# A change to a kernel

A Trainium2 kernel in raw Bass. Each change is traced through the code before it is run; then its result is given, and at the end why.

## The inputs

From the reference program:

~~~python
kernel_name = 'mk_seq_postln_d1_jaxref_r4_3dbb13'
~~~

The reference program's inputs, by name, type and shape:

~~~text
L0_attn_u: float32 [2, 2048, 256]
L0_attn_in_proj_w: float32 [256, 1288]
L0_attn_conv_weight: float32 [768, 1, 4]
L0_attn_conv_bias: float32 [768]
L0_attn_dt_bias: float32 [8]
L0_attn_A_log: float32 [8]
L0_attn_D_param: float32 [8]
L0_attn_norm_weight: float32 [512]
L0_attn_out_proj_w: float32 [512, 256]
L0_ffn_Wr: float32 [256, 8]
L0_ffn_W1: float32 [8, 256, 1024]
L0_ffn_b1: float32 [8, 1024]
L0_ffn_W2: float32 [8, 1024, 256]
L0_ffn_b2: float32 [8, 256]
~~~

## The kernel

This version passes the check below. Parts that the changes do not touch are left out, as marked.

~~~python
from contextlib import ExitStack
import numpy as np
import concourse.bass as bass
from concourse import mybir
ALU = mybir.AluOpType
ACT = mybir.ActivationFunctionType
AX = mybir.AxisListType.X
F32 = mybir.dt.float32
I32 = mybir.dt.int32
F32R = mybir.dt.float32r
HI_BITS = -(1 << 12)
P = 128
NB, L, D = 2, 2048, 256
DI, NS, NH, HD = 512, 128, 8, 64
TAPS = 4
NPROJ = 2 * DI + 2 * NS + NH
XT_TILES = (DI + 2 * NS) // P
XD_TILES = DI // P
NE, FF = 8, 1024
EPS = 1e-5
T = NB * L
NC = T // P
BLOCKS = T // P + NE - 1
LATE = 3
KD, KF, KI = D // P, FF // P, DI // P
M_ID, M_LE, M_GT, M_LT = range(4)
N_MASKS = 4
CW = N_MASKS * P + BLOCKS + NE + NC + P
ARENA = 50900
FILLS = 7
CONV = (TAPS - 1) * XT_TILES
SP_STEPS = 19
PARTS = [(0, NC // 2 - NB), (NC // 2 - NB, NC)]
ROUTE_ONEHOT = 8
def constants():
    k, m = np.arange(P)[:, None], np.arange(P)[None, :]
    masks = [k == m, k <= m, k > m, k < m]
    c, rest = np.zeros((P, CW), np.float32), N_MASKS * P
    for n, mask in enumerate(masks):
        c[:, n * P:(n + 1) * P] = mask
    c[:, rest:rest + BLOCKS] = np.arange(BLOCKS)
    c[:, rest + BLOCKS:rest + BLOCKS + NE] = NE - np.arange(NE)
    chunk = np.arange(NC)
    c[:, rest + BLOCKS + NE:CW - P] = (chunk % NB) * L + (chunk // NB) * P + k + 1
    c[:, CW - P:] = np.arange(P)
    return c
def wait(eng, sem, n):
    if not isinstance(n, int) or n > 0:
        eng.wait_ge(sem, n)
def settled(eng, turns):
    eng.sem_inc(turns, 1)
def edge(eng, sem, c, n):
    if isinstance(c, int):
        wait(eng, sem, n)
def on(c):
    return not isinstance(c, int) or 0 <= c < NC
def mamba_steps(eng, step, first):
    peeled, lag = 8, 6
    for t in range(first, peeled):
        step(t, t % 2)
    with eng.Fori(peeled // 2, NC // 2 - 1) as j:
        for par in range(2):
            step(2 * j + par, par)
    for t in range(NC - 2, NC + lag):
        step(t, t % 2)
def pre_steps(eng, pair_step, part_step):
    quads = NC // NB // 4
    for pair in range(4):
        pair_step(pair, pair, 0)
    for part in range(2):
        with eng.Fori(max(1, part * quads // 2), (part + 1) * quads // 2) as q:
            for r in range(4):
                pair_step(4 * q + r, r, part)
        part_step(part)
def block_steps(eng, step, first, last, before=None):
    for i in range(first, 8):
        step(i, i % 4, None)
    tail = (BLOCKS - 2) // 4 * 4
    with eng.Fori(2, tail // 4) as j:
        held = before(j) if before else None
        for r in range(4):
            step(4 * j + r, r, held)
    for i in range(tail, last):
        step(i, i % 4, None)
def build(nc, u, in_proj_w, conv_w, conv_b, dt_bias, a_log, d_param, norm_w, out_proj_w,
          wr, w1, b1, w2, b2, consts, out):
    x1_rows = nc.dram_tensor("x1_rows", [T + 1, D], F32, kind="Internal").ap()
    ctx = ExitStack()
    with ctx:
        wsize = KD * FF + KF * D
        wtotal = NE * wsize
        arena = ctx.enter_context(nc.sbuf_tensor("arena", [P, ARENA], F32))
        one_pass = ctx.enter_context(nc.sbuf_tensor("one_pass", [P, 2 * NH * P + P], F32R))
# ... lines 94 to 96 left out
        def carve(*shape):
            n = int(np.prod(shape))
            v = arena[:, at[0]:at[0] + n]
            at[0] += n
            if len(shape) == 2:
                v = v.rearrange("p (a b) -> p a b", a=shape[0])
            elif len(shape) == 3:
                v = v.rearrange("p (a b c) -> p a b c", a=shape[0], b=shape[1])
            return v
        w1_sb = arena[:, 0:NE * KD * FF].rearrange("p (e k f) -> p e k f", e=NE, k=KD)
        w2_sb = arena[:, NE * KD * FF:wtotal].rearrange("p (e k d) -> p e k d", e=NE, k=KF)
        at[0] = wtotal
        cst = carve(CW)
        masks = cst[:, 0:N_MASKS * P].rearrange("p (n m) -> p n m", n=N_MASKS)
        ident = masks[:, M_ID, :]
        iota_blk = cst[:, N_MASKS * P:N_MASKS * P + BLOCKS]
        prio = cst[:, N_MASKS * P + BLOCKS:N_MASKS * P + BLOCKS + NE]
        ids1 = cst[:, N_MASKS * P + BLOCKS + NE:CW - P]
        iota_slot = cst[:, CW - P:CW]
        ones = carve(P)
        half_neg = carve(2)
        logits = carve(NC, NE)
        wr_sb = carve(KD, NE)
        zrow = carve(D)
        persistent_end = at[0]
        b1_rep = carve(NE, FF)
        b2_rep = carve(NE, D)
        idx_f = carve(BLOCKS)
        idx_z = carve(BLOCKS)
        idx_i = carve(BLOCKS).bitcast(I32)
        prob_blk = carve(BLOCKS)
        eb_f = carve(BLOCKS)
        eb_i = carve(BLOCKS).bitcast(I32)
        idx_col = [carve(1).bitcast(I32) for _ in range(4)]
        idx_out = [carve(1).bitcast(I32) for _ in range(4)]
        temp_start = at[0]
        xg = [carve(D) for _ in range(4)]
        yo = [carve(D) for _ in range(4)]
        xgT = [carve(KD, P) for _ in range(2)]
        hp = [carve(FF) for _ in range(2)]
        hT = carve(KF, P)
        st2 = [carve(6) for _ in range(2)]
        mv2 = [carve(2) for _ in range(2)]
        rstd2 = [carve(2) for _ in range(2)]
        assert at[0] <= ARENA
        at[0] = temp_start
        lt = carve(NC, NE)
        ex = carve(NC, NE)
        onehot = carve(NC, NE)
        pref = [carve(NC, NE) for _ in range(2)]
        small = carve(16, NC)
        GT = 4
        oh_slot = [carve(GT, P) for _ in range(2)]
# ... lines 150 to 209 left out
        bank = [ctx.enter_context(nc.psum_tensor(f"bank{n}", [P, 512], F32)) for n in range(8)]
        def sem(name):
            return ctx.enter_context(nc.semaphore(name))
# ... lines 213 to 215 left out
        s_early = sem("early_experts_loaded")
        s_late = sem("late_experts_loaded")
        s_zrow = sem("zero_row_stored")
        s_fill = sem("fills_done")
# ... lines 220 to 233 left out
        s_ures = [sem(f"u_res_loaded{n}") for n in range(2)]
        s_x1st = [sem(f"x1_stored{n}") for n in range(2)]
        q_table = sem("table_touched")
        q_ut, q_ute = sem("u_and_x1_transposed"), sem("uT_and_x1T_ready")
# ... lines 238 to 242 left out
        q_ub, q_seg, q_exp, q_m = sem("a_mask_ready"), sem("segment_sums"), sem("decay_ready"), sem("m_ready")
        q_xdt, q_xdd, q_xd = sem("xdt_ready"), sem("xdd_ready"), sem("xD_ready")
        q_y, q_yv, q_sq = sem("y_products"), sem("y_steps"), sem("y_squared")
        q_st, q_sd, q_s = sem("state_product"), sem("state_decayed"), sem("state_updated")
        q_rms, q_yt, q_yte = sem("rms_steps"), sem("y_transposed"), sem("yT_ready")
        q_op, q_r, q_rstd, q_x1 = sem("out_product"), sem("residual_steps"), sem("rstd_steps"), sem("x1_ready")
        q_lg, q_lge = sem("logit_product"), sem("logits_ready")
        s_rv, s_rx, s_rp, s_ohs, s_inv = (sem("route_steps"), sem("route_exp"), sem("route_products"),
                                          sem("onehots_ready"), sem("slots_product"))
        s_route = sem("routing_done")
        g_idx, g_x = sem("gather_index_ready"), [sem(f"rows_gathered{n}") for n in range(4)]
        g_xt, g_xte = sem("xg_transposed"), sem("xgT_ready")
        g_w1, g_hb, g_h = sem("w1_product"), sem("h_biased"), sem("h_ready")
        g_ht, g_hte, g_w2 = sem("h_transposed"), sem("hT_ready"), sem("w2_product")
        g_r, g_rs, g_y = sem("block_residual_steps"), sem("block_rstd_steps"), sem("block_rows_ready")
        g_oidx, g_out = sem("scatter_index_ready"), [sem(f"rows_scattered{n}") for n in range(4)]
        def chunk_rows(c, par):
            return (c - par) * (P // 2) + par * L
        def heads(all_chunks, c, n=HD):
            return (all_chunks[:, bass.ds(c, 1), :].rearrange("p o h -> p (o h)").unsqueeze(2)
                    .broadcast_to([P, NH, n]))
        block = ctx.enter_context(nc.Block())
        @block.sync
        def _(sp):
            in_proj = in_proj_w.rearrange("(k p) n -> p k n", p=P)
            sp.dma_start(w_in[:, :, NPROJ - NH:], in_proj[:, :, NPROJ - NH:]).then_inc(s_param, 16)
            sp.dma_start(cst, consts).then_inc(s_const, 16)
            sp.dma_start(dtb_row, dt_bias.partition_broadcast(P)).then_inc(s_param, 16)
            sp.dma_start(negA, a_log.partition_broadcast(P)).then_inc(s_param, 16)
            def load_pair(pair, r, part):
                wait(sp, s_pre_t, pair - 3)
                sp.dma_start(pre_u[r], u[:, bass.ds(pair * P, P), :].rearrange("b p d -> p b d")).then_inc(s_pre_u[r], 16)
            pre_steps(sp, load_pair, lambda part: None)
            sp.dma_start(w_in[:, :, 0:NPROJ - NH], in_proj[:, :, 0:NPROJ - NH]).then_inc(s_param2, 16)
            sp.dma_start(w_out[:, :, :], out_proj_w.rearrange("(k p) n -> p k n", p=P)).then_inc(s_param2, 16)
            sp.dma_start(nw_col, norm_w).then_inc(s_param2, 16)
            sp.dma_start(cw_sb[:, :, :], conv_w).then_inc(s_param2, 16)
            sp.dma_start(cb_sb, conv_b).then_inc(s_param2, 16)
            sp.dma_start(d_row, d_param.partition_broadcast(P)).then_inc(s_param2, 16)
            sp.dma_start(wr_sb[:, :, :], wr.rearrange("(k p) e -> p k e", p=P)).then_inc(s_param2, 16)
            sp.wait_ge(s_fill, 1)
            sp.dma_start(x1_rows[T:T + 1, :], zrow[0:1, :]).then_inc(s_zrow, 16)
            def step(t, par):
                if on(t - 5):
                    wait(sp, q_x1, t - 4)
                    settled(sp, s_sp_turns)
                    sp.dma_start(x1_rows[bass.ds(chunk_rows(t - 5, 1 - par), P), :], u_res[1 - par]
                                 ).then_inc(s_x1st[1 - par], 16)
                if on(t + 2):
                    wait(sp, q_ut, t + 1)
                    c = t + 2
                    sp.dma_start(u_in[par], u[par, bass.ds((c - par) * (P // 2), P), :]).then_inc(s_uin[par], 16)
                c, p = t - 3, 1 - par
                if on(c):
                    if not isinstance(t, int) or t >= 5:
                        wait(sp, q_ut, t + 2)
                    wait(sp, s_x1st[p], 8 * (c - 2 - p) + 16)
                    settled(sp, s_sp_turns)
                    sp.dma_start(u_res[p], u[p, bass.ds((c - p) * (P // 2), P), :]).then_inc(s_ures[p], 16)
            mamba_steps(sp, step, -2)
            sp.wait_ge(q_lge, NC)
            sp.wait_ge(q_s, NC)
            sp.wait_ge(q_x1, NC)
            sp.wait_ge(q_sq, NC)
            for e in range(NE - LATE, NE):
                sp.dma_start(w1_sb[:, e, :, :], w1[e].rearrange("(k p) f -> p k f", p=P)).then_inc(s_late, 16)
                sp.dma_start(w2_sb[:, e, :, :], w2[e].rearrange("(k p) d -> p k d", p=P)).then_inc(s_late, 16)
            sp.dma_start(b1_rep[:, :, :].rearrange("p e f -> p (e f)"),
                         b1.rearrange("e f -> (e f)").partition_broadcast(P)).then_inc(s_late, 16)
            sp.dma_start(b2_rep[:, :, :].rearrange("p e f -> p (e f)"),
                         b2.rearrange("e f -> (e f)").partition_broadcast(P)).then_inc(s_late, 16)
        @block.gpsimd
        def _(pool):
            pool.memset(zrow, 0.0).then_inc(s_fill, 1)
            pool.memset(ones, 1.0).then_inc(s_fill, 1)
            pool.memset(half_neg, -0.5).then_inc(s_fill, 1)
            pool.memset(state[0][:, :, :], 0.0).then_inc(s_fill, 1)
            pool.memset(state[1][:, :, :], 0.0).then_inc(s_fill, 1)
            for par in range(2):
                pool.memset(xbc[par][:, :, 0:TAPS - 1], 0.0).then_inc(s_fill, 1)
            pool.wait_ge(s_fill, FILLS)
# ... lines 324 to 328 left out
            def step(t, par):
# ... lines 330 to 357 left out
                if on(c):
                    wait(pool, q_r, 3 * c + 3)
                    wait(pool, q_x1, c - 1)
                    settled(pool, s_pool_turns)
                    pool.tensor_scalar(rstd[:, p:p + 1], mv[p][:, 1:2], EPS, None, ALU.add).then_inc(q_rstd, 1)
                    wait(pool, q_rstd, 2 * c + 1)
                    pool.tensor_tensor(rstd[:, p:p + 1], rstd[:, p:p + 1], half_neg[:, 0:1], ALU.pow
# ... lines 365 to 368 left out
            for par in range(2):
                pool.wait_ge(s_x1st[par], 16 * NC // 2)
            limit_in, limit_out = T, T - 1
            def bstep(i, r, held):
                ok = lambda k: not isinstance(k, int) or 0 <= k < BLOCKS
                if ok(i + 2):
                    c, q = i + 2, (r + 2) % 4
                    wait(pool, g_y, c - 3)
                    pool.tensor_copy(idx_col[q], idx_i[:, bass.ds(c, 1)]).then_inc(g_idx, 1)
                    wait(pool, g_idx, c + 1)
                    settled(pool, s_pool_turns)
                    pool.indirect_dma_start(xg[q], None, x1_rows[:, :],
                                            bass.IndirectOffsetOnAxis(ap=idx_col[q], axis=0),
                                            bounds_check=limit_in, oob_is_err=False).then_inc(g_x[q], 16)
                if ok(i - 1):
                    c, q = i - 1, (r - 1) % 4
                    p = (r - 1) % 2
                    wait(pool, g_r, 4 * c + 4)
                    wait(pool, g_y, c - 1)
                    settled(pool, s_pool_turns)
                    pool.tensor_scalar(rstd2[p][:, 0:1], mv2[p][:, 1:2], EPS, None, ALU.add).then_inc(g_rs, 1)
                    wait(pool, g_rs, 2 * c + 1)
                    pool.tensor_tensor(rstd2[p][:, 1:2], rstd2[p][:, 0:1], half_neg[:, 0:1], ALU.pow
                                       ).then_inc(g_rs, 1)
                if ok(i - 2):
                    c, q = i - 2, (r - 2) % 4
                    wait(pool, g_out[q], 4 * (c - q))
                    pool.tensor_copy(idx_out[q], idx_i[:, bass.ds(c, 1)]).then_inc(g_oidx, 1)
                    wait(pool, g_oidx, c + 1)
                    wait(pool, g_y, c + 1)
                    settled(pool, s_pool_turns)
                    pool.indirect_dma_start(out, bass.IndirectOffsetOnAxis(ap=idx_out[q], axis=0), yo[q], None,
                                            bounds_check=limit_out, oob_is_err=False).then_inc(g_out[q], 16)
# ... lines 402 to 405 left out
        def _(pe):
            pe.wait_ge(s_const, 16)
            pe.wait_ge(s_param, 48)
            def transposes(pair, r):
                pe.wait_ge(s_pre_u[r], 4 * (pair - r) + 16)
                wait(pe, s_pre_ev, pair - 1)
                for b in range(NB):
                    for k in range(KD):
                        mm = pe.transpose(bank[r % 2][:, (b * KD + k) * P:(b * KD + k + 1) * P],
                                          pre_u[r][:, b, k * P:(k + 1) * P], ident)
                mm.then_inc(s_pre_t, 1)
            def products(pair, r, part):
                pe.wait_ge(s_pre_ev, pair + 1)
                for b in range(NB):
                    for k in range(KD):
                        mm = pe.matmul(bank[(2, 6)[part]][:, bass.ds(pair * (NB * NH) + b * NH, NH)],
                                       pre_uT[r % 2][:, b * KD + k, :], w_in[:, k, NPROJ - NH:NPROJ],
                                       start=(k == 0), stop=(k == KD - 1))
                mm.then_inc(s_pre_dt, 1)
            def pre_pair(pair, r, part):
                transposes(pair, r)
                if not isinstance(pair, int) or pair > 0:
                    products(pair - 1, (r - 1) % 4, part)
            def pre_part(part):
                if part == 1:
                    products(NC // NB - 1, 3, part)
            pre_steps(pe, pre_pair, pre_part)
            def turn(c, behind):
                return min(c + behind, NC) if isinstance(c, int) else c + behind
            def u_and_x1(t, par):
                if on(t + 1) or on(t - 5):
# ... lines 437 to 448 left out
                    mm.then_inc(q_ut, 1)
            def channels(t, par):
                c, p = t, par
                if on(c):
                    wait(pe, q_ute, c + 1)
                    wait(pe, q_tap, c)
                    for m in range(XT_TILES):
                        lo = DI + m * P
                        for k in range(KD):
                            mm = pe.matmul(bank[m // 3][:, (m % 3) * P:(m % 3 + 1) * P], w_in[:, k, lo:lo + P],
                                           uT[p][:, k, :], start=(k == 0), stop=(k == KD - 1))
                    mm.then_inc(q_inx, 1)
# ... lines 461 to 474 left out
            def step(t, par):
# ... lines 476 to 534 left out
                if on(c):
# ... lines 536 to 539 left out
                    for k in range(KI):
                        mm = pe.transpose(bank[2][:, k * P:(k + 1) * P], yf[:, k * P:(k + 1) * P], ident)
                    mm.then_inc(q_yt, 1)
                c, p = t - 2, par
# ... lines 544 to 554 left out
            pe.matmul(bank[1][:, 0:NC * NE], ones, flat(onehot), start=True, stop=True).then_inc(s_rp, 1)
            for g in range(NC // GT):
                pe.wait_ge(s_ohs, 3 + g + 1)
                for c in range(GT * g, GT * g + GT):
                    mm = pe.matmul(bank[2][:, 0:2 * BLOCKS], oh_slot[g % 2][:, c % GT, :], oh_blk[:, :, c, :],
                                   start=(c == 0), stop=(c == NC - 1))
                mm.then_inc(s_inv, 1)
            pe.wait_ge(s_route, 1)
            pe.wait_ge(s_early, 32 * (NE - LATE))
            pe.wait_ge(s_late, 32 * LATE + 32)
            def experts(j):
                return [pe.value_load(eb_i[0:1, bass.ds(4 * j + r, 1)], min_val=0, max_val=NE - 1)
                        for r in range(-1, 4)]
            def bstep(i, r, held):
                ok = lambda k: not isinstance(k, int) or 0 <= k < BLOCKS
                def expert(k, n):
                    if held is not None:
                        return held[n + 1]
                    return pe.value_load(eb_i[0:1, k:k + 1], min_val=0, max_val=NE - 1)
                if ok(i + 1):
                    c, q, p = i + 1, (r + 1) % 4, (r + 1) % 2
                    wait(pe, g_x[q], 4 * (c - q) + 16)
                    wait(pe, g_xte, c)
                    for k in range(KD):
                        mm = pe.transpose(bank[0][:, k * P:(k + 1) * P], xg[q][:, k * P:(k + 1) * P], ident)
                    mm.then_inc(g_xt, 1)
                if ok(i - 1):
                    c, p = i - 1, (r - 1) % 2
                    wait(pe, g_h, 2 * c + 2)
                    wait(pe, g_hte, 2 * c)
                    for k in range(KF):
                        mm = pe.transpose(bank[3 + k // 4][:, (k % 4) * P:(k % 4 + 1) * P],
                                          hp[p][:, k * P:(k + 1) * P], ident)
                    mm.then_inc(g_ht, 1)
                if ok(i):
                    c, p = i, r % 2
                    wait(pe, g_xte, c + 1)
                    wait(pe, g_hb, 2 * (c - 1))
                    e = expert(c, r)
                    for n in range(2):
                        for k in range(KD):
                            mm = pe.matmul(bank[(1, 6)[p] + n][:, :], xgT[p][:, k, :],
                                           w1_sb[:, bass.ds(e, 1), k, n * 512:(n + 1) * 512]
                                           .rearrange("p o f -> p (o f)"), start=(k == 0), stop=(k == KD - 1))
                        mm.then_inc(g_w1, 1)
                if ok(i - 1):
                    c, p = i - 1, (r - 1) % 2
                    wait(pe, g_hte, 2 * c + 2)
                    wait(pe, g_r, 4 * (c - 1) + 1)
                    e = expert(c, r - 1)
                    for k in range(KF):
                        mm = pe.matmul(bank[5][:, 0:D], hT[:, k, :], w2_sb[:, bass.ds(e, 1), k, :]
                                       .rearrange("p o d -> p (o d)"), start=(k == 0), stop=(k == KF - 1))
                    mm.then_inc(g_w2, 1)
            block_steps(pe, bstep, -1, BLOCKS + 1, experts)
        @block.scalar
        def _(act):
            act.wait_ge(s_param, 48)
            act.activation(negA, negA, ACT.Exp).then_inc(s_negA, 1)
            def pre_pair(pair, r, part):
                act.wait_ge(s_pre_t, pair + 1)
                wait(act, s_pre_dt, pair - 1)
                act.copy(pre_uT[r % 2].rearrange("p k t -> p (k t)"), bank[r % 2][:, :]).then_inc(s_pre_ev, 1)
            def pre_part(part):
                lo, hi = PARTS[part]
                act.wait_ge(s_sp, 1 + SP_STEPS * part + 2)
                act.activation(dta[:, lo:hi, :], dta[:, lo:hi, :], ACT.Exp, scale=-1.0).then_inc(s_spx, 1)
            pre_steps(act, pre_pair, pre_part)
            act.wait_ge(q_ut, 1)
            act.copy(uT[0].rearrange("p k t -> p (k t)"), bank[0][:, 0:D]).then_inc(q_ute, 1)
            act.wait_ge(s_sums, 1)
            flat = lambda v: v.rearrange("p c h -> p (c h)")
# ... lines 627 to 631 left out
            def step(t, par):
                if isinstance(t, int) and t < NE - LATE:
                    act.dma_start(w1_sb[:, t, :, :], w1[t].rearrange("(k p) f -> p k f", p=P)).then_inc(s_early, 16)
                    act.dma_start(w2_sb[:, t, :, :], w2[t].rearrange("(k p) d -> p k d", p=P)).then_inc(s_early, 16)
                if on(t):
                    wait(act, q_table, t)
# ... lines 638 to 659 left out
                if on(c):
                    wait(act, q_xt, c + 1)
                    wait(act, q_xdt, c - 1)
                    wait(act, q_xd, c - 1)
                    act.copy(x_sb[p].rearrange("p h d -> p (h d)"), bank[4][:, :]).then_inc(q_xte, 1)
                    wait(act, q_bc, c + 1)
                    wait(act, q_st, c - 1)
                    wait(act, q_cbm, c + 1)
                    act.copy(b_sb[p], bank[7][:, 0:P]).then_inc(q_be, 1)
                c, p = t - 1, 1 - par
                if on(c):
# ... lines 671 to 680 left out
                if on(t + 1) or on(t - 5):
                    wait(act, q_ut, t + 2)
                    if on(t - 5):
                        wait(act, q_lg, t - 5)
                        mm = act.copy(x1T.rearrange("p k t -> p (k t)"), bank[0][:, D:2 * D])
                    if on(t + 1):
                        mm = act.copy(uT[1 - par].rearrange("p k t -> p (k t)"), bank[0][:, 0:D])
                    mm.then_inc(q_ute, 1)
                c, p = t - 3, 1 - par
                if on(c):
                    wait(act, q_yt, c + 1)
                    wait(act, q_op, c)
                    act.copy(yT.rearrange("p k t -> p (k t)"), bank[2][:, :]).then_inc(q_yte, 1)
                c, p = t, par
                if on(c):
                    wait(act, q_conv, CONV * c + CONV)
                    wait(act, q_y, c - 1)
                    act.activation(xs[p], cv[p], ACT.Silu).then_inc(q_silx, 1)
            mamba_steps(act, step, 0)
            act.wait_ge(s_rv, 2)
            act.activation(ex, lt, ACT.Exp).then_inc(s_rx, 1)
            act.wait_ge(s_route, 1)
            def bstep(i, r, held):
                ok = lambda k: not isinstance(k, int) or 0 <= k < BLOCKS
                if ok(i + 1):
                    c, p = i + 1, (r + 1) % 2
                    wait(act, g_xt, c + 1)
                    wait(act, g_w1, 2 * (c - 1))
                    act.copy(xgT[p].rearrange("p k t -> p (k t)"), bank[0][:, 0:D]).then_inc(g_xte, 1)
                if ok(i - 1):
                    c, p = i - 1, (r - 1) % 2
                    wait(act, g_ht, c + 1)
                    wait(act, g_w2, c)
                    for n in range(2):
                        act.copy(hT[:, 4 * n:4 * n + 4, :].rearrange("p k t -> p (k t)"), bank[3 + n][:, :]).then_inc(g_hte, 1)
                if ok(i):
                    c, p = i, r % 2
                    for n in range(2):
                        wait(act, g_hb, 2 * c + n + 1)
                        act.activation(hp[p][:, n * 512:(n + 1) * 512], hp[p][:, n * 512:(n + 1) * 512],
                                       ACT.Gelu).then_inc(g_h, 1)
            block_steps(act, bstep, -1, BLOCKS + 1)
        @block.vector
        def _(dve):
            n = [0]
            def sp_step(ins):
                n[0] += 1
                ins.then_inc(s_sp, 1)
                dve.wait_ge(s_sp, n[0])
            dve.wait_ge(s_negA, 1)
            sp_step(dve.tensor_scalar(negA, negA, -1.0, None, ALU.mult))
            for part, (lo, hi) in enumerate(PARTS):
                psum_dt = bank[(2, 6)[part]][:, lo * NH:hi * NH].rearrange("p (c h) -> p c h", h=NH)
                x, e, d, q, s, dt, a = (v[:, lo:hi, :] for v in (dtx, dta, dts, dtq, dtp, dt_all, a_all))
                row = lambda v: v.unsqueeze(1).broadcast_to([P, hi - lo, NH])
                dve.wait_ge(s_pre_dt, hi // NB)
                sp_step(dve.tensor_tensor(x, psum_dt, row(dtb_row), ALU.add))
                sp_step(dve.scalar_tensor_tensor(out=e, in0=x, scalar=-1.0, in1=x, op0=ALU.mult, op1=ALU.max))
                dve.wait_ge(s_spx, part + 1)
                sp_step(dve.tensor_scalar(d, e, 2.0, None, ALU.add))
                sp_step(dve.reciprocal(d, d))
                sp_step(dve.tensor_tensor(d, d, e, ALU.mult))
                sp_step(dve.tensor_tensor(q, d, d, ALU.mult))
                sp_step(dve.tensor_scalar(s, q, 1.0 / 19, None, ALU.mult))
                for k in range(17, 1, -2):
                    sp_step(dve.scalar_tensor_tensor(out=s, in0=s, scalar=1.0 / k, in1=q, op0=ALU.add, op1=ALU.mult))
                sp_step(dve.scalar_tensor_tensor(out=s, in0=s, scalar=1.0, in1=d, op0=ALU.add, op1=ALU.mult))
                sp_step(dve.tensor_scalar(x, x, 0.0, None, ALU.max))
                sp_step(dve.scalar_tensor_tensor(out=dt, in0=s, scalar=2.0, in1=x, op0=ALU.mult, op1=ALU.add))
                sp_step(dve.tensor_tensor(a, dt, row(negA), ALU.mult))
            assert n[0] == 1 + 2 * SP_STEPS, n[0]
            dve.tensor_scalar(a_hi.bitcast(I32), a_all.bitcast(I32), HI_BITS, None, ALU.bitwise_and).then_inc(s_split, 1)
            dve.wait_ge(s_split, 1)
            dve.tensor_tensor(a_lo, a_all, a_hi, ALU.subtract).then_inc(s_split, 1)
            dve.tensor_copy(mask_gt, masks[:, M_GT, :]).then_inc(s_split, 1)
            dve.wait_ge(s_param2, 112)
            for k in range(KI):
                mm = dve.tensor_scalar(w_out[:, k, :], w_out[:, k, :], nw_col[:, k:k + 1], None, ALU.mult)
            mm.then_inc(s_wout, 1)
            dve.wait_ge(s_sumx, 2)
# ... lines 761 to 764 left out
            def step(t, par):
                def taps(c, p, k):
                    wait(dve, q_conv, CONV * c + XT_TILES * k) if k else wait(dve, q_tap, c + 1)
                    for m in range(XT_TILES):
                        dve.scalar_tensor_tensor(out=cv[p][:, m, :], in0=xbc[p][:, m, k:k + P],
                                                 scalar=cw_sb[:, m, k:k + 1], in1=cv[p][:, m, :], op0=ALU.mult,
                                                 op1=ALU.add).then_inc(q_conv, 1)
                if on(t):
                    taps(t, par, 0)
# ... lines 774 to 798 left out
                if on(r):
# ... lines 800 to 803 left out
                    dve.scalar_tensor_tensor(out=u_res[p], in0=bank[3][:, 0:D], scalar=rms[:, p:p + 1], in1=u_res[p],
                                             op0=ALU.mult, op1=ALU.add).then_inc(q_r, 1)
                if on(c):
                    wait(dve, q_yv, 4 * c + 1)
                    dve.tensor_tensor(y[p], bank[5][:, :].rearrange("p (h d) -> p h d", h=NH), y[p],
                                      ALU.add).then_inc(q_yv, 1)
                if on(r):
                    wait(dve, q_r, 3 * r + 1)
                    dve.bn_stats(bst[p], u_res[p]).then_inc(q_r, 1)
                if on(c):
                    wait(dve, q_yv, 4 * c + 2)
                    wait(dve, q_xd, c + 1)
                    dve.tensor_tensor(y[p], y[p], xD[p], ALU.add).then_inc(q_yv, 1)
                if on(r):
                    wait(dve, q_r, 3 * r + 2)
# ... lines 819 to 821 left out
                if on(c):
# ... lines 823 to 828 left out
                    dve.tensor_tensor(state[p], bank[4][:, :].rearrange("p (h d) -> p h d", h=NH), sdec[p],
                                      ALU.add).then_inc(q_s, 1)
                if on(t - 6):
                    wait(dve, q_lg, t - 5)
# ... lines 833 to 842 left out
            def rv(ins):
                r[0] += 1
                ins.then_inc(s_rv, 1)
                dve.wait_ge(s_rv, r[0])
# ... lines 847 to 864 left out
            while d < NC:
                rv(dve.tensor_copy(pref[1 - a][:, 0:d, :], pref[a][:, 0:d, :]))
                rv(dve.tensor_tensor(pref[1 - a][:, d:, :], pref[a][:, d:, :], pref[a][:, :NC - d, :], ALU.add))
                a, d = 1 - a, 2 * d
            blocks_i, blocks, end0, end1, start = (tiny[:, k, :] for k in range(5))
            rv(dve.tensor_scalar(blocks, pref[a][:, NC - 1, :], float(P - 1), None, ALU.add))
            rv(dve.tensor_copy(blocks_i.bitcast(I32), blocks))
            rv(dve.tensor_scalar(blocks_i.bitcast(I32), blocks_i.bitcast(I32), 7, None, ALU.logical_shift_right))
            rv(dve.tensor_copy(blocks, blocks_i.bitcast(I32)))
            rv(dve.tensor_copy(end0, blocks))
            ends, d = [end0, end1], 1
            while d < NE:
                rv(dve.tensor_copy(ends[1][:, 0:d], ends[0][:, 0:d]))
                rv(dve.tensor_tensor(ends[1][:, d:], ends[0][:, d:], ends[0][:, :NE - d], ALU.add))
                ends, d = ends[::-1], 2 * d
            end = ends[0]
            rv(dve.tensor_tensor(start, end, blocks, ALU.subtract))
            rv(dve.tensor_scalar(start, start, float(P), None, ALU.mult))
            rv(dve.tensor_tensor(lt, pref[a], ex, ALU.subtract))
            rv(dve.tensor_tensor(lt, lt, start.unsqueeze(1).broadcast_to([P, NC, NE]), ALU.add))
            rv(dve.tensor_tensor(lt.rearrange("p c e -> p (c e)"), bank[0][:, 0:NC * NE],
                                 lt.rearrange("p c e -> p (c e)"), ALU.add))
            rv(dve.tensor_tensor(lt, lt, onehot, ALU.mult))
            rv(dve.tensor_reduce(pos, lt, AX, ALU.add))
            rv(dve.tensor_copy(tmp_i, pos))
            rv(dve.tensor_scalar(slot_i, tmp_i, P - 1, None, ALU.bitwise_and))
            rv(dve.tensor_scalar(blk_i, tmp_i, 7, None, ALU.logical_shift_right))
            rv(dve.tensor_copy(slot, slot_i))
            rv(dve.tensor_copy(blk, blk_i))
            rv(dve.tensor_tensor(ge, iota_blk.unsqueeze(2).broadcast_to([P, BLOCKS, NE]),
                                 end.unsqueeze(1).broadcast_to([P, BLOCKS, NE]), ALU.is_ge))
            rv(dve.tensor_reduce(eb_f, ge, AX, ALU.add))
            rv(dve.tensor_scalar(eb_f, eb_f, float(NE - 1), None, ALU.min))
            rv(dve.tensor_copy(eb_i, eb_f))
            over_blk = lambda v: v.unsqueeze(2).broadcast_to([P, NC, BLOCKS])
            dve.tensor_tensor(oh_blk[:, 0, :, :], iota_blk.unsqueeze(1).broadcast_to([P, NC, BLOCKS]), over_blk(blk),
                              ALU.is_equal).then_inc(s_ohs, 1)
            dve.wait_ge(s_ohs, 1)
            dve.tensor_tensor(oh_blk[:, 1, :, :], oh_blk[:, 0, :, :], over_blk(prob), ALU.mult).then_inc(s_ohs, 1)
            dve.wait_ge(s_ohs, 2)
            dve.tensor_tensor(oh_blk[:, 0, :, :], oh_blk[:, 0, :, :], over_blk(ids1), ALU.mult).then_inc(s_ohs, 1)
            for g in range(NC // GT):
                wait(dve, s_inv, g - 1)
                dve.tensor_tensor(oh_slot[g % 2], iota_slot.unsqueeze(1).broadcast_to([P, GT, P]),
                                  slot[:, GT * g:GT * g + GT].unsqueeze(2).broadcast_to([P, GT, P]),
                                  ALU.is_equal).then_inc(s_ohs, 1)
            dve.wait_ge(s_inv, NC // GT)
            rv(dve.tensor_scalar(idx_z, bank[2][:, 0:BLOCKS], 0.0, float(T + 1), ALU.is_equal, ALU.mult))
            rv(dve.scalar_tensor_tensor(out=idx_f, in0=bank[2][:, 0:BLOCKS], scalar=-1.0, in1=idx_z,
                                        op0=ALU.add, op1=ALU.add))
            rv(dve.tensor_copy(prob_blk, bank[2][:, BLOCKS:2 * BLOCKS]))
            dve.tensor_copy(idx_i, idx_f).then_inc(s_route, 1)
            dve.wait_ge(s_route, 1)
            dve.wait_ge(s_late, 32 * LATE + 32)
            def experts(j):
                return [dve.value_load(eb_i[0:1, bass.ds(4 * j + r, 1)], min_val=0, max_val=NE - 1)
                        for r in range(-1, 4)]
            def bstep(i, r, held):
                ok = lambda k: not isinstance(k, int) or 0 <= k < BLOCKS
                def expert(k, n):
                    if held is not None:
                        return held[n + 1]
                    return dve.value_load(eb_i[0:1, k:k + 1], min_val=0, max_val=NE - 1)
                if ok(i):
                    c, p = i, r % 2
                    e = expert(c, r)
                    for n in range(2):
                        wait(dve, g_w1, 2 * c + n + 1)
                        wait(dve, g_ht, c - 1)
                        dve.tensor_tensor(hp[p][:, n * 512:(n + 1) * 512], bank[(1, 6)[p] + n][:, :],
                                          b1_rep[:, bass.ds(e, 1), n * 512:(n + 1) * 512].rearrange("p o f -> p (o f)"),
                                          ALU.add).then_inc(g_hb, 1)
                if ok(i - 1):
                    c, q, p = i - 1, (r - 1) % 4, (r - 1) % 2
                    wait(dve, g_w2, c + 1)
                    wait(dve, g_out[q], 4 * (c - q))
                    e = expert(c, r - 1)
                    dve.tensor_tensor(yo[q], bank[5][:, 0:D], b2_rep[:, bass.ds(e, 1), :].rearrange("p o d -> p (o d)"),
                                      ALU.add).then_inc(g_r, 1)
                    wait(dve, g_r, 4 * c + 1)
                    dve.scalar_tensor_tensor(out=yo[q], in0=yo[q], scalar=prob_blk[:, bass.ds(c, 1)], in1=xg[q],
                                             op0=ALU.mult, op1=ALU.add).then_inc(g_r, 1)
                    wait(dve, g_r, 4 * c + 2)
                    dve.bn_stats(st2[p], yo[q]).then_inc(g_r, 1)
                    wait(dve, g_r, 4 * c + 3)
                    wait(dve, g_rs, 2 * (c - 1))
                    settled(dve, s_dve_turns)
                    dve.bn_aggr(mv2[p], st2[p]).then_inc(g_r, 1)
                if ok(i - 1):
                    c, q, p = i - 1, (r - 1) % 4, (r - 1) % 2
                    wait(dve, g_rs, 2 * c + 2)
                    dve.tensor_scalar(yo[q], yo[q], mv2[p][:, 0:1], rstd2[p][:, 1:2], ALU.subtract,
                                      ALU.mult).then_inc(g_y, 1)
            block_steps(dve, bstep, 0, BLOCKS + 1, experts)
_INS = ["L0_attn_u", "L0_attn_in_proj_w", "L0_attn_conv_weight", "L0_attn_conv_bias", "L0_attn_dt_bias",
        "L0_attn_A_log", "L0_attn_D_param", "L0_attn_norm_weight", "L0_attn_out_proj_w",
        "L0_ffn_Wr", "L0_ffn_W1", "L0_ffn_b1", "L0_ffn_W2", "L0_ffn_b2"]
def kernel(**inputs):
    import concourse.bacc as bacc
    from concourse.bass_utils import run_bass_kernel_spmd as run
    nc = bacc.Bacc("TRN2", target_bir_lowering=False, num_devices=1)
    arrays, args = {}, []
    channels = lambda a: a.reshape(a.shape[0] // P, P, -1).swapaxes(0, 1)
    for name in _INS:
        a = np.asarray(inputs[name])
        if name.endswith("conv_weight"):
            a = channels(a)
        elif name.endswith(("conv_bias", "norm_weight")):
            a = channels(a)[:, :, 0]
        a = np.ascontiguousarray(a)
        arrays[f"in_{name}"] = a
        args.append(nc.dram_tensor(f"in_{name}", a.shape, mybir.dt.from_np(a.dtype), kind="ExternalInput").ap())
    arrays["in_constants"] = constants()
    args.append(nc.dram_tensor("in_constants", (P, CW), F32, kind="ExternalInput").ap())
    out = nc.dram_tensor("out", (T, D), F32, kind="ExternalOutput").ap()
    build(nc, *args, out)
    r = run(nc, [arrays], core_ids=[0])
    return r.results[0]["out"].reshape(NB, L, D)
~~~

## The check

Each version is built for the chip and then run in the instruction-level simulator with its race detector on. The run must end, and the outputs must be finite and agree with the reference within bounds. A version can fail by a data race, a semaphore race, a deadlock, NaN or inf, wrong values, a read of memory that it has not written, or a refusal by the build. The simulator fills memory that was never written with NaN and refuses most reads of bytes that still belong to an earlier tile.

## Change 1, to the kernel above

~~~diff
--- before.py
+++ after.py
@@ -119,7 +119,7 @@
         wr_sb = carve(KD, NE)
         zrow = carve(D)
         persistent_end = at[0]
-        b1_rep = carve(NE, FF)
+        b1_col = carve(NE, KF)
         b2_rep = carve(NE, D)
         idx_f = carve(BLOCKS)
         idx_z = carve(BLOCKS)
@@ -133,8 +133,9 @@
         xg = [carve(D) for _ in range(4)]
         yo = [carve(D) for _ in range(4)]
         xgT = [carve(KD, P) for _ in range(2)]
-        hp = [carve(FF) for _ in range(2)]
-        hT = carve(KF, P)
+        w1_cur = [carve(KD, FF) for _ in range(2)]
+        b1_cur = [carve(KF) for _ in range(2)]
+        hT = [carve(KF, P) for _ in range(2)]
         st2 = [carve(6) for _ in range(2)]
         mv2 = [carve(2) for _ in range(2)]
         rstd2 = [carve(2) for _ in range(2)]
@@ -252,8 +253,7 @@
         s_route = sem("routing_done")
         g_idx, g_x = sem("gather_index_ready"), [sem(f"rows_gathered{n}") for n in range(4)]
         g_xt, g_xte = sem("xg_transposed"), sem("xgT_ready")
-        g_w1, g_hb, g_h = sem("w1_product"), sem("h_biased"), sem("h_ready")
-        g_ht, g_hte, g_w2 = sem("h_transposed"), sem("hT_ready"), sem("w2_product")
+        g_cur, g_w1, g_h, g_w2 = sem("w1_and_b1_fetched"), sem("w1_product"), sem("hT_ready"), sem("w2_product")
         g_r, g_rs, g_y = sem("block_residual_steps"), sem("block_rstd_steps"), sem("block_rows_ready")
         g_oidx, g_out = sem("scatter_index_ready"), [sem(f"rows_scattered{n}") for n in range(4)]
         def chunk_rows(c, par):
@@ -304,11 +304,12 @@
             sp.wait_ge(q_s, NC)
             sp.wait_ge(q_x1, NC)
             sp.wait_ge(q_sq, NC)
+            for par in range(2):
+                sp.wait_ge(s_x1st[par], 16 * NC // 2)
             for e in range(NE - LATE, NE):
                 sp.dma_start(w1_sb[:, e, :, :], w1[e].rearrange("(k p) f -> p k f", p=P)).then_inc(s_late, 16)
                 sp.dma_start(w2_sb[:, e, :, :], w2[e].rearrange("(k p) d -> p k d", p=P)).then_inc(s_late, 16)
-            sp.dma_start(b1_rep[:, :, :].rearrange("p e f -> p (e f)"),
-                         b1.rearrange("e f -> (e f)").partition_broadcast(P)).then_inc(s_late, 16)
+            sp.dma_start(b1_col[:, :, :].rearrange("p e k -> p (e k)"), b1).then_inc(s_late, 16)
             sp.dma_start(b2_rep[:, :, :].rearrange("p e f -> p (e f)"),
                          b2.rearrange("e f -> (e f)").partition_broadcast(P)).then_inc(s_late, 16)
         @block.gpsimd
@@ -564,46 +565,35 @@
             pe.wait_ge(s_late, 32 * LATE + 32)
             def experts(j):
                 return [pe.value_load(eb_i[0:1, bass.ds(4 * j + r, 1)], min_val=0, max_val=NE - 1)
-                        for r in range(-1, 4)]
+                        for r in range(-1, 3)]
             def bstep(i, r, held):
                 ok = lambda k: not isinstance(k, int) or 0 <= k < BLOCKS
-                def expert(k, n):
-                    if held is not None:
-                        return held[n + 1]
-                    return pe.value_load(eb_i[0:1, k:k + 1], min_val=0, max_val=NE - 1)
                 if ok(i + 1):
-                    c, q, p = i + 1, (r + 1) % 4, (r + 1) % 2
+                    c, q = i + 1, (r + 1) % 4
                     wait(pe, g_x[q], 4 * (c - q) + 16)
                     wait(pe, g_xte, c)
                     for k in range(KD):
                         mm = pe.transpose(bank[0][:, k * P:(k + 1) * P], xg[q][:, k * P:(k + 1) * P], ident)
                     mm.then_inc(g_xt, 1)
+                if ok(i):
+                    c, p = i, r % 2
+                    wait(pe, g_cur, 2 * c + 2)
+                    wait(pe, g_xte, c + 1)
+                    wait(pe, g_h, 2 * (c - 1))
+                    for m in range(KF):
+                        for k in range(KD):
+                            mm = pe.matmul(bank[(1, 6)[p] + m // 4][:, (m % 4) * P:(m % 4 + 1) * P],
+                                           w1_cur[p][:, k, m * P:(m + 1) * P], xgT[p][:, k, :],
+                                           start=(k == 0), stop=(k == KD - 1))
+                        if m % 4 == 3:
+                            mm.then_inc(g_w1, 1)
                 if ok(i - 1):
                     c, p = i - 1, (r - 1) % 2
                     wait(pe, g_h, 2 * c + 2)
-                    wait(pe, g_hte, 2 * c)
+                    wait(pe, g_r, 4 * (c - 2) + 1)
+                    e = held[r] if held is not None else pe.value_load(eb_i[0:1, c:c + 1], min_val=0, max_val=NE - 1)
                     for k in range(KF):
-                        mm = pe.transpose(bank[3 + k // 4][:, (k % 4) * P:(k % 4 + 1) * P],
-                                          hp[p][:, k * P:(k + 1) * P], ident)
-                    mm.then_inc(g_ht, 1)
-                if ok(i):
-                    c, p = i, r % 2
-                    wait(pe, g_xte, c + 1)
-                    wait(pe, g_hb, 2 * (c - 1))
-                    e = expert(c, r)
-                    for n in range(2):
-                        for k in range(KD):
-                            mm = pe.matmul(bank[(1, 6)[p] + n][:, :], xgT[p][:, k, :],
-                                           w1_sb[:, bass.ds(e, 1), k, n * 512:(n + 1) * 512]
-                                           .rearrange("p o f -> p (o f)"), start=(k == 0), stop=(k == KD - 1))
-                        mm.then_inc(g_w1, 1)
-                if ok(i - 1):
-                    c, p = i - 1, (r - 1) % 2
-                    wait(pe, g_hte, 2 * c + 2)
-                    wait(pe, g_r, 4 * (c - 1) + 1)
-                    e = expert(c, r - 1)
-                    for k in range(KF):
-                        mm = pe.matmul(bank[5][:, 0:D], hT[:, k, :], w2_sb[:, bass.ds(e, 1), k, :]
+                        mm = pe.matmul(bank[3 + p][:, 0:D], hT[p][:, k, :], w2_sb[:, bass.ds(e, 1), k, :]
                                        .rearrange("p o d -> p (o d)"), start=(k == 0), stop=(k == KF - 1))
                     mm.then_inc(g_w2, 1)
             block_steps(pe, bstep, -1, BLOCKS + 1, experts)
@@ -707,18 +697,15 @@
                     wait(act, g_xt, c + 1)
                     wait(act, g_w1, 2 * (c - 1))
                     act.copy(xgT[p].rearrange("p k t -> p (k t)"), bank[0][:, 0:D]).then_inc(g_xte, 1)
-                if ok(i - 1):
-                    c, p = i - 1, (r - 1) % 2
-                    wait(act, g_ht, c + 1)
-                    wait(act, g_w2, c)
-                    for n in range(2):
-                        act.copy(hT[:, 4 * n:4 * n + 4, :].rearrange("p k t -> p (k t)"), bank[3 + n][:, :]).then_inc(g_hte, 1)
                 if ok(i):
                     c, p = i, r % 2
+                    wait(act, g_w2, c - 1)
                     for n in range(2):
-                        wait(act, g_hb, 2 * c + n + 1)
-                        act.activation(hp[p][:, n * 512:(n + 1) * 512], hp[p][:, n * 512:(n + 1) * 512],
-                                       ACT.Gelu).then_inc(g_h, 1)
+                        wait(act, g_w1, 2 * c + n + 1)
+                        for m in range(4 * n, 4 * n + 4):
+                            mm = act.activation(hT[p][:, m, :], bank[(1, 6)[p] + n][:, (m % 4) * P:(m % 4 + 1) * P],
+                                                ACT.Gelu, bias=b1_cur[p][:, m:m + 1])
+                        mm.then_inc(g_h, 1)
             block_steps(act, bstep, -1, BLOCKS + 1)
         @block.vector
         def _(dve):
@@ -896,6 +883,8 @@
             rv(dve.tensor_reduce(eb_f, ge, AX, ALU.add))
             rv(dve.tensor_scalar(eb_f, eb_f, float(NE - 1), None, ALU.min))
             rv(dve.tensor_copy(eb_i, eb_f))
+            for par in range(2):
+                dve.wait_ge(s_x1st[par], 16 * NC // 2)
             over_blk = lambda v: v.unsqueeze(2).broadcast_to([P, NC, BLOCKS])
             dve.tensor_tensor(oh_blk[:, 0, :, :], iota_blk.unsqueeze(1).broadcast_to([P, NC, BLOCKS]), over_blk(blk),
                               ALU.is_equal).then_inc(s_ohs, 1)
@@ -918,28 +907,28 @@
             dve.wait_ge(s_late, 32 * LATE + 32)
             def experts(j):
                 return [dve.value_load(eb_i[0:1, bass.ds(4 * j + r, 1)], min_val=0, max_val=NE - 1)
-                        for r in range(-1, 4)]
+                        for r in range(-1, 5)]
             def bstep(i, r, held):
                 ok = lambda k: not isinstance(k, int) or 0 <= k < BLOCKS
                 def expert(k, n):
                     if held is not None:
                         return held[n + 1]
                     return dve.value_load(eb_i[0:1, k:k + 1], min_val=0, max_val=NE - 1)
-                if ok(i):
-                    c, p = i, r % 2
-                    e = expert(c, r)
-                    for n in range(2):
-                        wait(dve, g_w1, 2 * c + n + 1)
-                        wait(dve, g_ht, c - 1)
-                        dve.tensor_tensor(hp[p][:, n * 512:(n + 1) * 512], bank[(1, 6)[p] + n][:, :],
-                                          b1_rep[:, bass.ds(e, 1), n * 512:(n + 1) * 512].rearrange("p o f -> p (o f)"),
-                                          ALU.add).then_inc(g_hb, 1)
+                if ok(i + 1):
+                    c, p = i + 1, (r + 1) % 2
+                    e = expert(c, r + 1)
+                    wait(dve, g_w1, 2 * (c - 1))
+                    dve.tensor_copy(w1_cur[p].rearrange("p k f -> p (k f)"), w1_sb[:, bass.ds(e, 1), :, :]
+                                    .rearrange("p o k f -> p (o k f)")).then_inc(g_cur, 1)
+                    wait(dve, g_h, 2 * (c - 1))
+                    dve.tensor_copy(b1_cur[p], b1_col[:, bass.ds(e, 1), :].rearrange("p o k -> p (o k)")
+                                    ).then_inc(g_cur, 1)
                 if ok(i - 1):
                     c, q, p = i - 1, (r - 1) % 4, (r - 1) % 2
                     wait(dve, g_w2, c + 1)
                     wait(dve, g_out[q], 4 * (c - q))
                     e = expert(c, r - 1)
-                    dve.tensor_tensor(yo[q], bank[5][:, 0:D], b2_rep[:, bass.ds(e, 1), :].rearrange("p o d -> p (o d)"),
+                    dve.tensor_tensor(yo[q], bank[3 + p][:, 0:D], b2_rep[:, bass.ds(e, 1), :].rearrange("p o d -> p (o d)"),
                                       ALU.add).then_inc(g_r, 1)
                     wait(dve, g_r, 4 * c + 1)
                     dve.scalar_tensor_tensor(out=yo[q], in0=yo[q], scalar=prob_blk[:, bass.ds(c, 1)], in1=xg[q],
@@ -955,7 +944,7 @@
                     wait(dve, g_rs, 2 * c + 2)
                     dve.tensor_scalar(yo[q], yo[q], mv2[p][:, 0:1], rstd2[p][:, 1:2], ALU.subtract,
                                       ALU.mult).then_inc(g_y, 1)
-            block_steps(dve, bstep, 0, BLOCKS + 1, experts)
+            block_steps(dve, bstep, -1, BLOCKS + 1, experts)
 _INS = ["L0_attn_u", "L0_attn_in_proj_w", "L0_attn_conv_weight", "L0_attn_conv_bias", "L0_attn_dt_bias",
         "L0_attn_A_log", "L0_attn_D_param", "L0_attn_norm_weight", "L0_attn_out_proj_w",
         "L0_ffn_Wr", "L0_ffn_W1", "L0_ffn_b1", "L0_ffn_W2", "L0_ffn_b2"]
@@ -971,6 +960,8 @@
             a = channels(a)
         elif name.endswith(("conv_bias", "norm_weight")):
             a = channels(a)[:, :, 0]
+        elif name.endswith("ffn_b1"):
+            a = channels(a.reshape(-1))[:, :, 0]
         a = np.ascontiguousarray(a)
         arrays[f"in_{name}"] = a
         args.append(nc.dram_tensor(f"in_{name}", a.shape, mybir.dt.from_np(a.dtype), kind="ExternalInput").ap())
~~~

### Trace

1. The hunks in order.
   - Carve: `b1_rep` (8192 words) becomes `b1_col` (64). `hp` goes, `w1_cur` and `b1_cur` arrive, `hT` is doubled.
   - Semaphores: `g_hb`, `g_ht`, `g_hte` go and `g_cur` arrives.
   - Sync: waits on `s_x1st` before the late loads; one plain load of `b1`.
   - Tensor: `held` shrinks to 4 entries. The `hp` transposes go, the W1 product is swapped to give [f, token], and W2 writes `bank[3 + p]`.
   - Scalar: the `hT` copies go; Gelu reads PSUM with a bias.
   - Vector: `s_x1st` waits before `oh_blk`; `held` grows to 6; the bias add is replaced by copies into `w1_cur` and `b1_cur`; `yo` reads bank 3 or 4; blocks start at -1.
   - Host: `b1` is reshaped.

2. Space. `persistent_end` = 32768 + 719 + 128 + 2 + 256 + 16 + 256 = 34145. `temp_start` = 34145 + 64 + 2048 + 234 + 8 = 36499. The block buffers add 1024 + 1024 + 512 + 4096 + 16 + 2048 + 12 + 4 + 4 = 8740, ending at 45239, under `ARENA` = 50900. Space closes for the printed buffers.

3. Overlays. `temp_start` moves down 8128 words, so the routing buffers lie over other mamba buffers than before. The mamba carves are left out, so which ones cannot be said. The new `s_x1st` waits cover pending reads of `u_res` by the x1 stores: 16 * 32 // 2 = 256 per parity, which is 16 stores of 16. Whether `lt`, `pref` or `eb_f`, written before that wait, meet such a store stays undecided.

4. Host layout. `b1` flattened is 8192, reshaped to (64, 128, 1), swapped to (128, 64, 1), then [:, :, 0]. Column e*8 + m at partition p is b1[e, m*128 + p]. `b1_cur[p][:, m:m + 1]` is then the bias of features m*128 .. m*128+127, which are the partitions of the swapped product. The late total is 6*16 + 32 = 128 = `32 * LATE + 32`. Right.

5. The W1 product. lhsT `w1_cur[p][:, k, m * P:(m + 1) * P]` is [d, f] and `xgT[p][:, k, :]` is [d, token], so out is [f, token], as W2 needs for its stationary `hT`. Four groups share a bank, each with `start=(k == 0)`. Does a later start spoil an earlier group? The Trainium skill states that the first-matmul flag clears bits and not data. The groups run one after the other, on disjoint columns, so finished sums stay.

6. PSUM reuse. W1 block c writes banks 1,2 or 6,7 after `wait(pe, g_h, 2 * (c - 1))`, meaning both Gelu halves of block c-2 have read them. For c=2 that is 2, for c=20 it is 38, for c=38 it is 74. Gelu half 0 reads one bank while half 1 is written in the next: different banks. W2 writes `bank[3 + p]` after `g_r` >= 4(c-2)+1, the `yo` add of block c-2. The routing use of banks 0 to 2 ends before `s_route`. No collision.

7. `hT` and bias. Gelu of block c waits `g_w2` >= c-1, so W2 of block c-2 has read `hT[p]`. The scalar engine has no direct wait on `g_cur`, so is `b1_cur` ready? The tensor engine waited `g_cur` >= 2c+2 before the matmuls that raise `g_w1`, and Gelu waits `g_w1`; the chain holds. `b1_cur` is rewritten after `g_h` >= 2(c-1). The `g_h` increment sits on the fourth activation; the skill describes that engine's queue as strict FIFO, and its updates fire on completion.

8. Removed waits. `g_ht` and `g_hte` guarded `hp`, the banks 3,4 transposes and the scalar engine's copies into `hT`, all gone. `g_hb` guarded `hp` and the W1 banks; `g_h` now does the latter. `xgT` keeps `g_w1` >= 2(c-1).

9. Indices. Vector: `held` holds offsets -1..4. Fetch uses `expert(c, r + 1)`, giving held[r+2], offset r+1; at r=3 it is held[5], present. The residual uses held[r], offset r-1. Tensor: `held[r]` of offsets -1..2, offset r-1, right. The last dynamic trip is j=8, column 36, below 39. The peeled step -1 has r=3, fetching c=0 into p=0. Last fetch is c=38 at i=38.

10. Deadlock. Tensor step i needs `g_cur` 2i+2, given by vector step i-1. That step waits `g_h` 2(i-1) (scalar step i-2) and, for its fetch, `g_w1` 2(i-1) (tensor step i-2). Its residual part comes after the fetch and waits `g_w2` i-1, from tensor step i-1. The gather for block i+1 waits `g_y` i-2, from vector step i-2. Every need points to an earlier step, or an earlier part of the same one, so no cycle appears.

11. New reader of `w1_sb`. The copy `dve.tensor_copy(w1_cur[p]..., w1_sb[:, bass.ds(e, 1), :, :]...)` moves the read of W1 from the tensor engine to the vector engine. Experts 0..4 are written by `act.dma_start(w1_sb[:, t, :, :], ...).then_inc(s_early, 16)`, and the printed wait is `pe.wait_ge(s_early, 32 * (NE - LATE))`, on the tensor engine alone. What does the vector engine hold before its first fetch? It has `dve.wait_ge(s_route, 1)`, raised by itself, and `dve.wait_ge(s_late, 32 * LATE + 32)`, which counts only the sync queue's loads of experts 5..7 and the biases.

12. Could order arrive by another engine? The vector engine waits `s_inv` = 8 before `s_route`, but the tensor engine raises `s_inv` before its `s_early` wait, so that wait is not passed on. The sync engine's waits before the late loads (`q_lge`, `q_s`, `q_x1`, `q_sq`, `s_x1st`) concern mamba work. The scalar engine only issues the early loads; issuing is not landing, and the skill says only the full completion count shows that data has landed.

13. First trips. Fetch c=0: `wait(dve, g_w1, -2)` emits nothing, `g_h` -2 nothing. Fetch c=1: thresholds 0, nothing. Fetch c=2: `g_w1` >= 2, raised by the tensor engine after `s_early` >= 160, so from there the read is ordered. Blocks 0 and 1 are unordered. Their expert is the count of `end` at or below the block number; with expert 0 holding tokens, block 0 reads `w1_sb[:, 0]`, an early expert. The left-out vector lines could hold an `s_early` wait, but no printed vector operand before this change touched `w1_sb`.

14. Weighing. The unordered read of early W1 by the first two copies exists on every schedule, though the DMAs have probably landed by then, so values would look right and a race detector would name it. The shifted overlays of step 3 are a second possible source of the same class. Shapes, banks, counts and the loop order close. Forecast: a data race between the early expert loads and the vector engine's copy into `w1_cur`.

Verdict before the run: it fails with a data race (chance of passing: 10 in 100).

### Result

The version failed with a data race.

~~~text
RaceCondition: Single-core race (core 0)
READ(arena) without proper synchronization with prior op WRITE(arena) that updates early_experts_loaded to 16, but this READ only waited on early_experts_loaded >= 0. The prior op is SDMA packets on HWDGE queue of Activation (qActDynamicHW) engines 0,1,2,3,4,5,6,7,8,9,10,11,12,13,14,15 (#0 on engine 0).
Prior Instruction I-3932 : ACT DMACopy wait:S[fills_done]>=7 out=[dt.float32@arena_set:[[50900, 128], [1024, 2], [1, 1024]]] in=[dt.float32@in_L0_ffn_W1_set:[[1024, 128], [131072, 2], [1, 1024]]] queue=qActDynamicHW mode=Copy oob_is_err=True cce_op=AluOpType.bypass single_packet=False ant_dge_precooked=True  update:S[early_experts_loaded]+=16
Current Instruction I-5819 : DVE TensorCopy out=[dt.float32@arena_set+39059:[[50900, 128], [1, 2048]]] in=[dt.float32@arena_set:R[DVE_tmp_5824][[50900, 128], [1, 2048]]]  update:S[w1_and_b1_fetched]++1
~~~

## Trying a fix

Step 11 found this fault. The message's prior DMACopy is the scalar queue's load of `w1_sb[:, 0]`, raising `early_experts_loaded` (`s_early`) to 16; the current DVE TensorCopy, updating `w1_and_b1_fetched` (`g_cur`), is the fetch into `w1_cur`. The vector engine needs its own wait for 32 * 5 = 160.

~~~diff
--- before.py
+++ after.py
@@ -905,4 +905,5 @@
             dve.tensor_copy(idx_i, idx_f).then_inc(s_route, 1)
             dve.wait_ge(s_route, 1)
+            dve.wait_ge(s_early, 32 * (NE - LATE))
             dve.wait_ge(s_late, 32 * LATE + 32)
             def experts(j):
~~~

The vector engine now holds all ten early loads, 10 * 16 = 160, before its first fetch, the same count the tensor engine waits for. The loads wait only for earlier work, so no deadlock follows. The remaining risk is a second fault that the first hid: the shifted overlays of step 3, or an unguarded reuse in the block loop, such as `xg` or `hT`. The printed waits for those close, so a pass is more likely than not. Chance of passing: 77 in 100.

The patched version passed the check.

The pass confirms that the `s_early` wait was the missing order and that steps 5 to 10 hold a second fault no more than step 3 does, as far as the simulator shows; the patched version was not run on a chip. The patch cures the fault and keeps the whole change. The vector engine gives up only a start of its block work ahead of the ten early loads.

## Why change 1 failed

The deciding rule is the one in the Trainium skill's DMA page: only the full completion count means that the data has landed. In the earlier kernel only the tensor engine read `w1_sb`, behind `pe.wait_ge(s_early, 32 * (NE - LATE))`.

On a chip the read is equally unordered, but the loads are issued many mamba steps earlier; whether stale bytes would be read is not run.

The trace in hindsight. Steps 11 to 13 decided it, and they hold.

Step 9 is false in "Last fetch is c=38 at i=38": the fetch takes c = i + 1, so it comes at i = 37.

Step 3 rested on left-out carves. The patched version adds only the wait and keeps those overlays, so in the simulator that doubt is settled. Its pass also bears out what steps 5 to 10 conclude on banks, indices and deadlock.

To carry over. When a read of DMA-loaded data moves to another engine, list every semaphore that counts loads of the bytes it may read and check that the new engine is ordered after the full count of each, directly or through a chain, before it first reads them. Look at the first trips above all, where small thresholds emit no wait.
